# A change to a kernel

A Trainium2 kernel in Tile for eight cores. Each change is traced through the code before it is run; then its result is given, and at the end why.

## The inputs

From the reference program:

~~~python
kernel_name = 'mk_xattn_ffn_d1_seqx_r8_073fe8'
~~~

The reference program's inputs, by name, type and shape, before any split over the cores:

~~~text
x: bfloat16 [8, 128, 256]
ctx_512: bfloat16 [8, 128, 64]
L0_xattn_Wq: bfloat16 [256, 256]
L0_xattn_Wkv_expand: bfloat16 [512, 64]
L0_xattn_Wout: bfloat16 [256, 256]
L0_ffn_gate_weight: bfloat16 [8, 256]
L0_ffn_gate_lora_A: bfloat16 [16, 256]
L0_ffn_gate_lora_B: bfloat16 [8, 16]
L0_ffn_gate_up_proj: bfloat16 [8, 256, 256]
L0_ffn_down_proj: bfloat16 [8, 128, 256]
L0_ffn_gup_lora_A: bfloat16 [8, 16, 256]
L0_ffn_gup_lora_B: bfloat16 [8, 256, 16]
L0_ffn_down_lora_A: bfloat16 [8, 16, 128]
L0_ffn_down_lora_B: bfloat16 [8, 256, 16]
~~~

## The kernel

This version passes the check below.

~~~python
import math
from contextlib import ExitStack
import concourse.tile as tile
from concourse import mybir
from concourse.libnrt import (
    PhysicalAddress,
    get_dma_mask_from_physical,
    logical_to_physical_core_id,
)
BF = mybir.dt.bfloat16
F32 = mybir.dt.float32
U32 = mybir.dt.uint32
ALU = mybir.AluOpType
ACTF = mybir.ActivationFunctionType
AX = mybir.AxisListType
NEG = -1.0e30
EPS_HI = 207.0 / 4096.0
def input_shard_spec():
    ax = ("core_a", "core_b", "hbm")
    return {"x": (ax, None, None), "ctx_512": (ax, None, None)}
def kernel(tc, ins, outs):
    nc = tc.nc
    out = outs[0]
    V, S, G, T = nc.vector, nc.scalar, nc.gpsimd, nc.tensor
    with ExitStack() as stack:
        sb = stack.enter_context(tc.sbuf_pool(name="sb", bufs=1))
        ps = stack.enter_context(tc.psum_pool(name="ps", bufs=1))
        def st(shape, dt=BF, name=None):
            return sb.tile(shape, dt, name=name, tag=name)
        def bank(name, tag, dt=F32):
            return ps.tile([128, 512 if dt == F32 else 1024], dt, name=name, tag=tag)
        def mm(o, l, r, start=False):
            T.matmul(o, lhsT=l, rhs=r, start=start, stop=True, skip_group_check=True)
        def evac(eng, o, i):
            if eng is S:
                S.copy(o, i)
            else:
                eng.tensor_copy(o, i)
        x_sb = st([128, 256], name="x_sb")
        ctx_sb = st([128, 64], name="ctx_sb")
        wq_sb = st([128, 2, 256], name="wq_sb")
        wkv_sb = st([128, 4, 64], name="wkv_sb")
        wout_sb = st([128, 2, 256], name="wout_sb")
        gw_sb = st([8, 256], name="gw_sb")
        gA_sb = st([16, 256], name="gA_sb")
        gBT_sb = st([16, 8], name="gBT_sb")
        gup_sb = st([128, 2, 8, 256], name="gup_sb")
        down_sb = st([128, 8, 256], name="down_sb")
        uA_sb = st([128, 256], name="uA_sb")
        uB_sb = st([128, 2, 8, 16], name="uB_sb")
        uBx = st([128, 16, 16], name="uBx")
        dA_sb = st([128, 128], name="dA_sb")
        dB_sb = st([128, 2, 8, 16], name="dB_sb")
        mine = st([128, 256], name="mine")
        every = st([128, 7, 256], name="every")
        ident = st([128, 128], name="ident")
        maskS = st([128, 128], name="maskS")
        maskT = st([128, 128], name="maskT")
        cmat = st([128, 2, 256], name="cmat")
        o256 = st([128, 128], name="o256")
        msk = st([128, 2], F32, name="msk")
        msk2 = st([128, 2], F32, name="msk2")
        iota8 = st([128, 2, 8], F32, name="iota8")
        mhalf = st([128, 1], F32, name="mhalf")
        epc = st([128, 2], name="epc")
        eps = st([128, 1], F32, name="eps")
        vE = st([128, 16, 17], name="vE")
        dAp = st([128, 1152], name="dAp")
        ENG = mybir.EngineType
        with tc.manual_schedule():
            def ld(o, i, slow=False):
                nc.sync.dma_start(out=o, in_=i, allow_slow_non_contiguous=slow)
            ld(x_sb[:], ins["x"][0])
            ld(wkv_sb[:].rearrange("p c l -> p (c l)"), ins["L0_xattn_Wkv_expand"][:, :].rearrange("(p c) l -> p (c l)", p=128))
            ld(wq_sb[:], ins["L0_xattn_Wq"][:, :].rearrange("(c p) h -> p c h", p=128))
            ld(ctx_sb[:], ins["ctx_512"][0])
            ld(wout_sb[:], ins["L0_xattn_Wout"][:, :].rearrange("(c p) h -> p c h", p=128))
            ld(uA_sb[:], ins["L0_ffn_gup_lora_A"][:, :, :].rearrange("e r h -> (e r) h"))
            ld(dA_sb[:], ins["L0_ffn_down_lora_A"][:, :, :].rearrange("e r i -> (e r) i"))
            ld(uBx[:], ins["L0_ffn_gup_lora_B"][:, :, :].rearrange("e (c p) r -> p (e c) r", p=128), slow=True)
            for c in range(2):
                ld(dB_sb[:, c], ins["L0_ffn_down_lora_B"][:, c * 128:(c + 1) * 128, :].rearrange("e p r -> p e r"), slow=True)
            ld(down_sb[:, 6:8], ins["L0_ffn_down_proj"][6:8].rearrange("e i h -> i e h"))
            for hc in range(2):
                ld(gup_sb[:, hc], ins["L0_ffn_gate_up_proj"][:, hc * 128:(hc + 1) * 128, :].rearrange("e p o -> p e o"))
            ld(down_sb[:, 0:6], ins["L0_ffn_down_proj"][0:6].rearrange("e i h -> i e h"))
            S.preload_act_table_set("natural_log_exp_and_others")
            wz = st([128, 128], name="wz")
            V.memset(wz[:], 0.0)
            V.memset(ident[:], 1.0)
            V.memset(maskS[:], 0.0)
            V.memset(maskT[:], 0.0)
            G.affine_select(out=ident[:], in_=ident[:], pattern=[[-1, 128]], compare_op=ALU.is_equal, fill=0.0, base=0, channel_multiplier=1)
            G.affine_select(out=maskS[:], in_=maskS[:], pattern=[[-1, 128]], compare_op=ALU.is_ge, fill=NEG, base=0, channel_multiplier=1)
            G.affine_select(out=maskT[:], in_=maskT[:], pattern=[[1, 128]], compare_op=ALU.is_ge, fill=NEG, base=0, channel_multiplier=-1)
            V.memset(eps[:], 1e-5)
            V.memset(mhalf[:], -0.5)
            V.memset(epc[:, 0:1], EPS_HI)
            V.memset(epc[:, 1:2], 16.0 * math.sqrt(1e-5) - EPS_HI)
            V.memset(vE[:, :, 16:17], 1.0)
            V.memset(o256[:], 1.0 / 256.0)
            for e2 in range(2):
                V.tensor_reduce(out=msk[:, e2:e2 + 1], in_=ident[:].rearrange("p (b e d) -> p e b d", e=2, d=16)[:, e2], axis=AX.XY, op=ALU.add)
            V.memset(cmat[:], -1.0 / 256.0)
            V.tensor_scalar_mul(msk2[:], msk[:], 2.0)
            G.dma_start(out=gw_sb[:], in_=ins["L0_ffn_gate_weight"][:, :])
            G.dma_start(out=gA_sb[:], in_=ins["L0_ffn_gate_lora_A"][:, :])
            G.dma_start(out=gBT_sb[:], in_=ins["L0_ffn_gate_lora_B"][:, :].rearrange("e r -> r e"), allow_slow_non_contiguous=True)
            G.iota(iota8[:], pattern=[[0, 2], [1, 8]], base=0, channel_multiplier=0, allow_small_or_imprecise_dtypes=True)
            G.affine_select(out=cmat[:], in_=cmat[:], pattern=[[128, 2], [-1, 256]], compare_op=ALU.not_equal, fill=255.0 / 256.0, base=0, channel_multiplier=1)
            G.memset(every[:].bitcast(F32), 0.0)
            G.memset(dAp[:].bitcast(F32), 0.0)
            dAm = st([128, 2, 128], name="dAm")
            G.memset(dAm[0:96].bitcast(F32), 0.0)
            gB2 = st([16, 8], name="gB2")
            G.tensor_scalar(out=gB2[:], in0=gBT_sb[:], scalar1=2.0, scalar2=None, op0=ALU.mult)
            cstack = ExitStack()
            cc = cstack.enter_context(tc.collective(replica_groups=[list(range(8))], shared_outs=[every[:]], sems=1))
            bc4 = lambda t: t[:].unsqueeze(1).to_broadcast([128, 4, 128])
            pS, pT = {}, {}
            def warm(o, n):
                for _ in range(n):
                    mm(o, ident[:], ident[:], start=True)
            for j in range(3):
                pS[j] = bank(f"pS{j}", f"s{j}")
                mm(pS[j][:], ident[:], bc4(maskS), start=True)
            pw = bank("p_warm", "m0")
            warm(pw[:, 0:128], 2)
            bs1 = st([128, 6], F32, name="bs1")
            mv1 = st([128, 2], F32, name="mv1")
            lv1 = st([128, 1], F32, name="lv1")
            rs1 = st([128, 1], F32, name="rs1")
            nmean = st([128, 1], name="nmean")
            xc = st([128, 256], name="xc")
            pmean = st([128, 1], name="pmean")
            nb16 = st([128, 1], F32, name="nb16")
            ctxT = st([64, 128], name="ctxT")
            WkT = st([64, 256], name="WkT")
            WvT = st([64, 256], name="WvT")
            WqT = st([128, 2, 256], name="WqT")
            xn = st([128, 256], name="xn")
            xnT = st([128, 256], name="xnT")
            V.bn_stats(out=bs1[:], in_=x_sb[:])
            V.bn_aggr(out=mv1[:], in_=bs1[:])
            S.activation(out=lv1[:], in_=mv1[:, 1:2], func=ACTF.Ln, bias=eps[:])
            S.activation(out=rs1[:], in_=lv1[:], func=ACTF.Exp, scale=-0.5)
            V.tensor_scalar_mul(nmean[:], mv1[:, 0:1], -1.0)
            V.tensor_scalar(out=xc[:], in0=x_sb[:], scalar1=mv1[:, 0:1], scalar2=None, op0=ALU.subtract)
            p_kv = bank("p_kv", "m1", BF)
            for c in range(4):
                T.transpose(p_kv[0:64, c * 128:128 + c * 128], wkv_sb[:, c], ident[:])
            wv = p_kv[0:64, 0:512].rearrange("p (c n) -> p n c", c=4)
            for a in range(2):
                evac(S, WkT[:, a * 128:(a + 1) * 128].rearrange("q (r n c) -> q r n c", r=4, n=8, c=4), wv[:, 0:64].rearrange("q (r a n) c -> q a r n c", r=4, a=2)[:, a])
            V.tensor_scalar(out=xn[:], in0=x_sb[:], scalar1=mv1[:, 0:1], scalar2=rs1[:], op0=ALU.subtract, op1=ALU.mult)
            V.tensor_scalar_mul(pmean[:], nmean[:], -1.0)
            V.tensor_scalar_mul(nb16[:], nmean[:], 1.0 / 16.0)
            p_wq = [bank("p_wq0", "t1", BF), bank("p_wq1", "s3", BF)]
            p_x = bank("p_x", "t0", BF)
            def wqT(hc):
                for oc in range(2):
                    T.transpose(p_wq[hc][:, oc * 128:(oc + 1) * 128], wq_sb[:, oc, hc * 128:(hc + 1) * 128], ident[:])
            T.transpose(p_wq[0][0:64, 512:640], ctx_sb[:], ident[:])
            wqT(0)
            wqT(1)
            for hc in range(2):
                T.transpose(p_x[:, hc * 128:(hc + 1) * 128], xn[:, hc * 128:(hc + 1) * 128], ident[:])
            for hc in range(2):
                T.transpose(p_kv[:, 512 + hc * 128:640 + hc * 128], uA_sb[:, hc * 128:(hc + 1) * 128], ident[:])
            for hc in range(2):
                evac((V, S)[hc], WqT[:, hc].rearrange("p (a r x) -> p a r x", a=2, r=4), p_wq[hc][:, 0:256].rearrange("p (r a x) -> p a r x", r=4, a=2))
            evac(V, ctxT[:], p_wq[0][0:64, 512:640])
            evac(V, xnT[:], p_x[:, 0:256])
            pk = [bank("p_k0", "m0"), bank("p_k1", "s3")]
            for a in range(2):
                mm(pk[a][:, 0:128], WkT[:, a * 128:(a + 1) * 128], ctxT[:], start=True)
            kM = st([128, 2, 2, 128], name="kM")
            for e2 in range(2):
                S.activation(out=kM[:, 0, e2], in_=pk[0][:, 0:128], func=ACTF.Copy, scale=msk[:, e2:e2 + 1])
            V.tensor_tensor(out=kM[:, 1], in0=pk[1][:, 0:128].unsqueeze(1).to_broadcast([128, 2, 128]), in1=msk[:].unsqueeze(2).to_broadcast([128, 2, 128]), op=ALU.mult)
            pq = [bank("p_q0", "t0"), bank("p_q1", "t1")]
            for a in range(2):
                for hc in range(2):
                    mm(pq[a][:, 0:128], WqT[:, hc, a * 128:(a + 1) * 128], xnT[:, hc * 128:(hc + 1) * 128], start=(hc == 0))
            qT = st([128, 2, 128], name="qT")
            for a in range(2):
                evac((S, V)[a], qT[:, a], pq[a][:, 0:128])
            gF = st([128, 2, 8], F32, name="gF")
            gC = st([128, 2, 8], F32, name="gC")
            ghl = st([128, 2, 2, 8], name="ghl")
            gT = st([128, 2, 2, 9], name="gT")
            G.memset(gT[:, 0, :, 8:9], 1.0 / 256.0)
            Wg2 = st([128, 2, 9], name="Wg2")
            p_g0 = p_kv[:].bitcast(F32)[:, 400:416]
            for hc in range(2):
                mm(p_g0[:, hc * 8:hc * 8 + 8], gw_sb[:, hc * 128:(hc + 1) * 128], ident[0:8, 0:8], start=(hc == 0))
                mm(p_g0[:, hc * 8:hc * 8 + 8], gA_sb[:, hc * 128:(hc + 1) * 128], gB2[:])
            T.transpose(p_kv[:, 864:992], dA_sb[:], ident[:])
            evac(V, gF[:].rearrange("p a e -> p (a e)"), p_g0)
            uAT = st([128, 2, 128], name="uAT")
            evac(V, uAT[:].rearrange("p a b -> p (a b)"), p_kv[:, 512:768])
            V.tensor_copy(dAp[:].rearrange("p (e x) -> p e x", x=144)[:, :, 0:16], p_kv[:, 864:992].rearrange("p (e r) -> p e r", r=16))
            evac(G, ghl[:, 0], gF[:])
            G.tensor_tensor(out=ghl[:, 1], in0=gF[:], in1=ghl[:, 0], op=ALU.subtract)
            def dAme(e2):
                G.tensor_scalar(out=dAm[96:128, e2], in0=dA_sb[96:128], scalar1=msk[96:128, e2:e2 + 1], scalar2=None, op0=ALU.mult)
            dAme(0)
            evac(S, WvT[:].rearrange("q (n c) -> q n c", c=4), wv[:, 64:128])
            def t_mask(j, tag):
                pT[j] = bank(f"pT{j}", tag)
                mm(pT[j][:], ident[:], bc4(maskT), start=True)
            pS[3] = bank("pS3", "s3")
            mm(pS[3][:], ident[:], bc4(maskS), start=True)
            for a in range(2):
                for j in range(4):
                    mm(pS[j][:, a * 256:(a + 1) * 256], qT[32 * j:32 * j + 32, a], kM[32 * j:32 * j + 32, a].rearrange("p e k -> p (e k)"))
            negm = st([128, 4, 4], name="negm")
            pj = {}
            def red(j):
                V.tensor_reduce(out=negm[:, j], in_=pS[j][:].rearrange("p (c k) -> p c k", c=4), axis=AX.X, op=ALU.max, negate=True)
            def madd_exp(j):
                for c in range(4):
                    mm(pT[j][:, c * 128:(c + 1) * 128], negm[:, j, c:c + 1].to_broadcast([128, 128]), ident[:])
                pj[j] = st([128, 4, 128], name=f"P{j}")
                S.activation(out=pj[j][:].rearrange("p c k -> p (c k)"), in_=pT[j][:], func=ACTF.Exp, scale=0.25)
            oN = st([128, 16, 16], name="oN")
            rcp = st([128, 16], F32, name="rcp")
            pO = {}
            def pvmm(j):
                if j % 2 == 0:
                    pO[j // 2] = bank(f"pO{j // 2}", ("m1", "t1")[j // 2])
                for c in range(4):
                    h = 4 * (j % 2) + c
                    mm(pO[j // 2][:, h * 17:(h + 1) * 17], pj[j][:, c], vE[:, 4 * j + c], start=(h == 0))
            def pOv(i):
                return pO[i][:, 0:136].rearrange("p (h d) -> p h d", d=17)
            def recip(i):
                V.reciprocal(rcp[:, 8 * i:8 * i + 8], pOv(i)[:, :, 16])
            def norm(i):
                V.tensor_tensor(out=oN[:, 8 * i:8 * i + 8], in0=pOv(i)[:, :, 0:16], in1=rcp[:, 8 * i:8 * i + 8].unsqueeze(2).to_broadcast([128, 8, 16]), op=ALU.mult)
            red(0)
            red(1)
            pT[0] = bank("pT0", "m1")
            for j, t in ((1, "t1"), (2, "t0"), (3, "m0")):
                t_mask(j, t)
            for a in range(2):
                for e2 in range(2):
                    for j in range(4):
                        c = a * 2 + e2
                        mm(pT[j][:, c * 128:(c + 1) * 128], kM[32 * j:32 * j + 32, a, e2], qT[32 * j:32 * j + 32, a], start=(j == 0 and c == 0))
            evac(G, uB_sb[:], uBx[:].rearrange("p (e c) r -> p c e r", c=2))
            p_v = bank("p_v", "s0")
            p_g = p_v[:, 400:512]
            madd_exp(0)
            G.affine_select(out=pj[0][:], in_=pj[0][:], pattern=[[0, 4], [1, 128]], compare_op=ALU.is_ge, fill=0.0, base=0, channel_multiplier=-1)
            madd_exp(1)
            mm(p_v[:, 0:256], ctxT[:], WvT[:], start=True)
            red(2)
            madd_exp(2)
            red(3)
            WoC = st([128, 2, 256], name="WoC")
            p_wc = {}
            def wc(a):
                p_wc[a] = bank(f"p_wc{a}", ("s1", "s0")[a])
                for oc in range(2):
                    mm(p_wc[a][:, 0:256], wout_sb[:, oc, a * 128:(a + 1) * 128], cmat[:, oc], start=(oc == 0))
            p_l = bank("p_l", "s2", BF)
            p_gm = p_l[:].bitcast(F32)[:, 448:456]
            for i in range(2):
                for hc in range(2):
                    mm(p_gm, o256[:], ghl[:, i, hc], start=(i == 0 and hc == 0))
            wc(0)
            madd_exp(3)
            evac(V, vE[:, :, 0:16], p_v[:, 0:256].rearrange("p (h d) -> p h d", d=16))
            V.tensor_tensor(out=gC[:], in0=gF[:], in1=p_gm.unsqueeze(1).to_broadcast([128, 2, 8]), op=ALU.subtract)
            evac(G, gT[:, 0, :, 0:8], gC[:])
            G.tensor_tensor(out=gT[:, 1, :, 0:8], in0=gC[:], in1=gT[:, 0, :, 0:8], op=ALU.subtract)
            dAme(1)
            evac(V, WoC[:, 0], p_wc[0][:, 0:256])
            pvmm(0)
            pvmm(1)
            recip(0)
            norm(0)
            dB2 = st([128, 256], name="dB2")
            uB2 = st([128, 2, 256], name="uB2")
            p_b = bank("p_b", "t0", BF)
            for c in range(2):
                T.transpose(p_b[:, c * 128:128 + c * 128], dB_sb[:, c].rearrange("p e r -> p (e r)"), ident[:])
                T.transpose(p_l[:, 256 + c * 128:384 + c * 128], uB_sb[:, c].rearrange("p e r -> p (e r)"), ident[:])
            wc(1)
            S.activation(out=dB2[:], in_=p_b[:, 0:256], func=ACTF.Copy, scale=2.0)
            evac(S, WoC[:, 1], p_wc[1][:, 0:256])
            S.preload_act_table_set("silu_and_others")
            def uB(e2):
                V.tensor_scalar(out=uB2[:, e2], in0=p_l[:, 256:512], scalar1=msk2[:, e2:e2 + 1], scalar2=None, op0=ALU.mult)
            uB(0)
            pvmm(2)
            p_oT0 = bank("p_oT0", "m0", BF)
            p_s = bank("p_s", "s1", BF)
            plg = p_s[:].bitcast(F32)[:, 500:509]
            p_g2 = p_s[:].bitcast(F32)[:, 400:418]
            oT = st([128, 2, 128], name="oT")
            xT = st([128, 256], name="xT")
            pvmm(3)
            px = bank("px", "s3")
            mm(px[:, 0:256], ident[:], x_sb[:], start=True)
            for i in range(2):
                mm(px[:, 256:257], ident[:], epc[:, i:i + 1])
            mm(px[:, 256:257], ident[:], pmean[:])
            T.transpose(p_oT0[:, 0:128], oN[:, 0:8].rearrange("p h d -> p (h d)"), ident[:])
            for hc in range(2):
                T.transpose(p_s[:, 256 + hc * 128:384 + hc * 128], x_sb[:, hc * 128:(hc + 1) * 128], ident[:])
            px2a = bank("px2a", "t0")
            mm(px2a[:, 0:128], xc[:, 0:128], ident[:], start=True)
            recip(1)
            norm(1)
            evac(V, oT[:, 0], p_oT0[:, 0:128])
            uB(1)
            Dm = st([128, 2, 256], name="Dm")
            Dl = st([128, 2, 256], name="Dl")
            p_d = bank("p_d", "m1")
            for a in range(2):
                for oc in range(2):
                    w = wout_sb[:, oc, a * 128:(a + 1) * 128]
                    mm(p_g2[:, a * 9:a * 9 + 9], w, gT[:, 0, oc], start=(a == 0 and oc == 0))
            mm(p_d[:, 0:256], dAm[:, 0], dB2[:], start=True)
            T.transpose(p_s[:, 0:128], oN[:, 8:16].rearrange("p h d -> p (h d)"), ident[:])
            mm(p_d[:, 256:512], dAm[:, 1], dB2[:])
            def x2mm(a):
                for hc in range(2):
                    mm(px2[hc][:, 0:128], WoC[:, a, hc * 128:(hc + 1) * 128], oT[:, a])
                mm(px[:, 0:256], oT[:, a], WoC[:, a])
            px2 = [px2a, bank("px2b", "t1")]
            mm(px2[1][:, 0:128], xc[:, 128:256], ident[:], start=True)
            x2mm(0)
            evac(V, oT[:, 1], p_s[:, 0:128])
            evac(V, xT[:], p_s[:, 256:512])
            evac(V, Wg2[:].rearrange("p a e -> p (a e)"), p_g2)
            x2mm(1)
            for hc in range(2):
                for i in range(2):
                    mm(plg[:, 0:8], xT[:, hc * 128:(hc + 1) * 128], gT[:, i, hc, 0:8], start=(hc == 0 and i == 0))
            for a in range(2):
                mm(plg, oT[:, a], Wg2[:, a])
            x2T = st([128, 2, 128], name="x2T")
            evac(S, x2T[:, 0], px2[0][:, 0:128])
            evac(V, x2T[:, 1], px2[1][:, 0:128])
            sq = st([128, 257], name="sq")
            ve2 = st([128, 1], F32, name="ve2")
            rs2 = st([128, 1], F32, name="rs2")
            mx = st([128, 8], F32, name="mx")
            ix = st([128, 8], U32, name="ix")
            dz = st([128, 1], F32, name="dz")
            th = st([128, 1], F32, name="th")
            m12 = st([128, 2, 8], F32, name="m12")
            msd = st([128, 2, 8], F32, name="msd")
            wt = st([128, 8], F32, name="wt")
            mh = st([128, 1], name="mh")
            mean2 = st([128, 1], F32, name="mean2")
            x2h = st([128, 128], F32, name="x2h")
            S.activation(out=sq[:], in_=px[:, 0:257], func=ACTF.Square, scale=1.0 / 16.0, bias=nb16[:], accum_out=ve2[:])
            G.tensor_tensor(out=rs2[:], in0=ve2[:], in1=mhalf[:], op=ALU.pow)
            V.max(out=mx[:], in_=plg[:, 0:8])
            V.max_index(out=ix[:], in_max=mx[:], in_values=plg[:, 0:8])
            V.tensor_scalar(out=dz[:], in0=mx[:, 0:1], scalar1=mx[:, 1:2], scalar2=0.5, op0=ALU.subtract, op1=ALU.mult)
            V.tensor_copy(mean2[:], plg[:, 8:9])
            V.tensor_tensor(out=m12[:], in0=iota8[:], in1=ix[:, 0:2].unsqueeze(2).to_broadcast([128, 2, 8]), op=ALU.is_equal)
            V.tensor_tensor(out=msd[:, 0], in0=m12[:, 0], in1=m12[:, 1], op=ALU.add)
            V.tensor_tensor(out=msd[:, 1], in0=m12[:, 0], in1=m12[:, 1], op=ALU.subtract)
            G.tensor_scalar(out=msd[:], in0=msd[:], scalar1=rs2[:], scalar2=0.5, op0=ALU.mult, op1=ALU.mult)
            evac(G, mh[:], mean2[:])
            V.tensor_scalar(out=x2h[:], in0=px[:, 128:256], scalar1=mean2[:], scalar2=None, op0=ALU.add)
            pm = px2[0][:, 256:384]
            for hc in range(2):
                mm(pm, uAT[:, hc], x2T[:, hc], start=(hc == 0))
            mT = st([128, 128], name="mT")
            evac(S, mT[:], pm)
            pgs = [bank(f"pg{q}", t) for q, t in enumerate(("s0", "s1", "t1", "m0"))]
            pu0 = bank("pu0", "s2")
            def gup(q, hc, start=False):
                w = gup_sb[:, hc, 2 * q:2 * q + 2]
                if q:
                    mm(pgs[q][:], x2T[:, hc], w.rearrange("p e o -> p (e o)"), start=start)
                else:
                    mm(pgs[0][:, 0:256], x2T[:, hc], w[:, :, 0:128], start=start)
                    mm(pu0[:, 0:256], x2T[:, hc], w[:, :, 128:256], start=start)
            gup(0, 0, True)
            gup(0, 1)
            mm(pgs[0][:, 0:256], mT[0:32], uB2[0:32, :, 0:128])
            for q in range(1, 4):
                mm(pgs[q][:], mT[32 * q:32 * q + 32], uB2[32 * q:32 * q + 32].rearrange("p e o -> p (e o)"), start=True)
            mm(pu0[:, 0:256], mT[0:32], uB2[0:32, :, 128:256])
            def dm(e2):
                evac(S, Dl[:, e2], p_d[:, e2 * 256:(e2 + 1) * 256])
                G.tensor_tensor(out=Dm[:, e2], in0=Dl[:, e2], in1=down_sb[:, 6 + e2], op=ALU.add)
            for q in (1, 2):
                for hc in range(2):
                    gup(q, hc)
            gup(3, 0)
            sg, hw, ph, hT = {}, {}, {}, {}
            def silu(q):
                sg[q] = st([128, 2, 128], name=f"sg{q}")
                g = pgs[q][:].rearrange("p (e c i) -> p e c i", e=2, c=2)[:, :, 0] if q else pgs[0][:, 0:256].rearrange("p (e i) -> p e i", e=2)
                S.activation(out=sg[q][:], in_=g, func=ACTF.Silu, scale=rs2[:])
            tags = ("t0", "t0", "s0", "s0", "s1", "s2", "s0", "t1")
            pz = None
            def gate(e):
                q, e2 = divmod(e, 2)
                if e2 == 0:
                    hw[q] = st([128, 2, 128], name=f"hw{q}")
                    hT[q] = st([128, 2, 128], name=f"hT{q}")
                V.scalar_tensor_tensor(out=hw[q][:, e2], in0=sg[q][:, e2], scalar=wt[:, e:e + 1], in1=pgs[q][:, e2 * 256 + 128:e2 * 256 + 256] if q else pu0[:, e2 * 128:e2 * 128 + 128], op0=ALU.mult, op1=ALU.mult)
            def tr(e):
                q, e2 = divmod(e, 2)
                if e2 == 0 or q >= 2:
                    ph[e] = bank(f"ph{e}", tags[e], BF)
                else:
                    ph[e] = ph[e - 1]
                o = 0 if q >= 2 else e2 * 128
                T.transpose(ph[e][:, o:o + 128], hw[q][:, e2], ident[:])
            def hTe(e, n=1):
                q, e2 = divmod(e, 2)
                evac(S, hT[q][:, e2:e2 + n].rearrange("p e t -> p (e t)"), ph[e][:, 0:n * 128])
            def z(e):
                mm(pz, dAp[:, e * 128:(e + 1) * 128], hT[e // 2][:, e % 2], start=(e == 0))
            def d(e):
                w = down_sb[:, e] if e < 6 else Dm[:, e - 6]
                mm(py[:, 0:128], hT[e // 2][:, e % 2], w[:, 128:256], start=(e == 0))
                mm(px[:, 0:128], hT[e // 2][:, e % 2], w[:, 0:128])
            dm(0)
            S.activation(out=th[:], in_=dz[:], func=ACTF.Tanh, scale=rs2[:])
            silu(0)
            V.scalar_tensor_tensor(out=wt[:], in0=msd[:, 1], scalar=th[:], in1=msd[:, 0], op0=ALU.mult, op1=ALU.add)
            dm(1)
            silu(1)
            for e in range(2):
                gate(e)
                tr(e)
            gup(3, 1)
            silu(2)
            mm(px[:, 0:128], ident[:], mh[:].to_broadcast([128, 128]))
            py = bank("py", "m1")
            hTe(0, 2)
            for e in (2, 3):
                gate(e)
                tr(e)
            silu(3)
            pz = ph[0][:].bitcast(F32)[:, 256:384]
            z(0)
            z(1)
            d(0)
            hTe(2, 2)
            gate(4)
            tr(4)
            d(1)
            hTe(4)
            gate(5)
            tr(5)
            hTe(5)
            z(2)
            z(3)
            d(2)
            gate(6)
            tr(6)
            hTe(6)
            z(4)
            z(5)
            zT = st([128, 128], name="zT")
            gate(7)
            tr(7)
            hTe(7)
            evac(V, zT[:], pz)
            d(3)
            d(4)
            d(5)
            d(6)
            mm(py[:, 0:128], zT[:], dB2[:, 128:256])
            mm(px[:, 0:128], zT[:], dB2[:, 0:128])
            d(7)
            V.tensor_tensor(out=mine[:, 128:256], in0=py[:, 0:128], in1=x2h[:], op=ALU.add)
            evac(S, mine[:, 0:128], px[:, 0:128])
            n_in = 0
            for arm in tc.SwitchCoreId([mybir.EngineType.Pool], n=128):
                rank = arm.logical % 8
                dst = logical_to_physical_core_id(arm.logical - rank, arm.node_id_4)
                if rank:
                    cc.remote_dma(every[:, rank - 1], mine[:], remote_sem=cc.sems[0], pid=dst % 8, routing_id=PhysicalAddress.from_phys(dst).rid, dma_engine_mask=get_dma_mask_from_physical(arm.pa.phys, dst))
                else:
                    n = 0
                    for r in range(1, 8):
                        src = logical_to_physical_core_id(arm.logical + r, arm.node_id_4)
                        n += bin(get_dma_mask_from_physical(src, dst)).count("1")
                    cc.wait_entry_barrier(synchronizes=[every[:]])
                    cc.wait_inc(cc.sems[0], n, acquire=[every[:]])
            cstack.close()
        nc.sync.dma_start(out=out[0], in_=mine[:])
        nc.sync.dma_start(out=out[1:8].rearrange("r p f -> p r f"), in_=every[:])
~~~

## The check

Each version is built for the chip and then run in the instruction-level simulator with its race detector on. The run must end, and the outputs must be finite and agree with the reference within bounds. A version can fail by a data race, a semaphore race, a deadlock, NaN or inf, wrong values, a read of memory that it has not written, or a refusal by the build. The simulator fills memory that was never written with NaN and refuses most reads of bytes that still belong to an earlier tile. Tile gives a tile its slot at its first write; tiles of one tag take their slots in the order in which the code first writes them, while other ready work may be reordered; a deadlock over slots is found when the kernel is built.

## Change 1, to the kernel above

~~~diff
--- before.py
+++ after.py
@@ -195,11 +195,9 @@
             for hc in range(2):
                 mm(p_g0[:, hc * 8:hc * 8 + 8], gw_sb[:, hc * 128:(hc + 1) * 128], ident[0:8, 0:8], start=(hc == 0))
                 mm(p_g0[:, hc * 8:hc * 8 + 8], gA_sb[:, hc * 128:(hc + 1) * 128], gB2[:])
-            T.transpose(p_kv[:, 864:992], dA_sb[:], ident[:])
             evac(V, gF[:].rearrange("p a e -> p (a e)"), p_g0)
             uAT = st([128, 2, 128], name="uAT")
             evac(V, uAT[:].rearrange("p a b -> p (a b)"), p_kv[:, 512:768])
-            V.tensor_copy(dAp[:].rearrange("p (e x) -> p e x", x=144)[:, :, 0:16], p_kv[:, 864:992].rearrange("p (e r) -> p e r", r=16))
             evac(G, ghl[:, 0], gF[:])
             G.tensor_tensor(out=ghl[:, 1], in0=gF[:], in1=ghl[:, 0], op=ALU.subtract)
             def dAme(e2):
@@ -211,6 +209,7 @@
                 mm(pT[j][:], ident[:], bc4(maskT), start=True)
             pS[3] = bank("pS3", "s3")
             mm(pS[3][:], ident[:], bc4(maskS), start=True)
+            mm(pS[3][:, 0:8], ident[0:32], wz[0:32, 0:8])
             for a in range(2):
                 for j in range(4):
                     mm(pS[j][:, a * 256:(a + 1) * 256], qT[32 * j:32 * j + 32, a], kM[32 * j:32 * j + 32, a].rearrange("p e k -> p (e k)"))
@@ -255,6 +254,8 @@
             G.affine_select(out=pj[0][:], in_=pj[0][:], pattern=[[0, 4], [1, 128]], compare_op=ALU.is_ge, fill=0.0, base=0, channel_multiplier=-1)
             madd_exp(1)
             mm(p_v[:, 0:256], ctxT[:], WvT[:], start=True)
+            p_dA = p_v[:].bitcast(BF)[:, 864:992]
+            T.transpose(p_dA, dA_sb[:], ident[:])
             red(2)
             madd_exp(2)
             red(3)
@@ -276,6 +277,7 @@
             evac(G, gT[:, 0, :, 0:8], gC[:])
             G.tensor_tensor(out=gT[:, 1, :, 0:8], in0=gC[:], in1=gT[:, 0, :, 0:8], op=ALU.subtract)
             dAme(1)
+            V.tensor_copy(dAp[:].rearrange("p (e x) -> p e x", x=144)[:, :, 0:16], p_dA.rearrange("p (e r) -> p e r", r=16))
             evac(V, WoC[:, 0], p_wc[0][:, 0:256])
             pvmm(0)
             pvmm(1)
~~~

### Trace

1. Hunk by hunk.
- Hunk 1 drops the `dA_sb` transpose into `p_kv` (tag m1, bf16 columns 864:992) and the V copy from there into `dAp`.
- Hunk 2 adds `mm(pS[3][:, 0:8], ident[0:32], wz[0:32, 0:8])` into the bank of tag s3.
- Hunk 3 views `p_v` (tag s0) as bf16 and transposes `dA_sb` into columns 864:992.
- Hunk 4 puts the copy into `dAp` after `dAme(1)`, reading `p_dA`.

2. Hunk 1: does any reader still want the removed `p_kv` columns? The remaining readers are the `WkT` and `WvT` evacuations (0:512), `uAT` (512:768) and `gF` through float32 columns 400:416, which are bf16 columns 800:832. None touches 864:992. `pT[0]`, next in m1, now waits on fewer accessors, so no wait loses its producer.

3. Hunk 3: does the view fit? `p_v` is 512 float32 columns, 2048 bytes, or 1024 bf16 columns. Columns 864:992 are bytes 1728 to 1984, float32 columns 432:496. The value matmul writes 0:256, bytes 0 to 1024. `p_g`, columns 400:512, is defined but never used in the printed code. The two regions are disjoint.

4. Does the transpose's flag behaviour hurt `p_v`? The Trainium skill's PSUM page says a 2-byte transpose clears the bank's written bits, not the data, and never accumulates. The value product is one matmul with `start=True`, finished with its accumulation, and no later matmul adds into `p_v`. The 128 bf16 outputs start at byte 1728, a multiple of 4, with unit step and even count, so each pair is an aligned word. `ctxT` occupies 64 rows and the transpose all 128, so the transpose shares row groups with the matmul before it. Input, identity and output are all bf16.

5. Hunk 4: who reads and releases s0? V does `evac(V, vE...)` from 0:256, later the copy from `p_dA`, then `evac(V, WoC[:, 0]...)`. The next tenant is `p_wc1`, first written in `wc(1)`, which the code issues after `pvmm(0)`, `pvmm(1)` and the four `p_b`/`p_l` transposes. The copy precedes it in the code and needs the transpose, already issued on TensorE ahead of `madd_exp(2)`. No cycle forms: V waits on an earlier T instruction, and `wc(1)` on an earlier V one.

6. Is `dAp` ready for `z`? `G.memset(dAp...)` comes early; the copy fills columns 0:16 of each 144-wide group, eight groups, 1152 columns. The first reader is `z(0)`, far later. The copy is bf16 PSUM to SBUF, legal on V.

7. Hunk 2: are the operands written and legal? `wz` is set by `V.memset(wz[:], 0.0)`, `ident` by memset and affine_select. Contraction is 32, output 128 by 8. `start` is False after the mask matmul set the bits of the whole bank, so zeros are added. Numerically it is neutral.

8. Which row tiles write s3? By hand: the mask matmul uses rows 0 to 127. The new one uses rows 0 to 31, row tile 0. Then for a=0: j=0 uses rows 0:32 into `pS[0]`; j=1 rows 32:64 into `pS[1]`; j=2 rows 64:96 into `pS[2]`; j=3 rows 96:128, row tile 3, into `pS[3]`, columns 0:256. For a=1, j=3 writes 256:512. Before the change each bank `pS[j]` had only row tile j besides the full-height mask.

9. Does something order the row-tile-0 write against the row-tile-3 write? Both output all 128 partitions, so they meet in every quadrant of one bank, and columns 0:8 overlap. The Trainium skill's PSUM page says different row tiles may not access one bank at once, that software must synchronise them, and that it measured a collision at four or more columns; this write has eight. Its TensorE page describes matmuls in distinct row groups as concurrent, a few nanoseconds apart. Tile gives two TensorE instructions queue order only, which does not cover row tiles.

10. Do the intervening instructions close it? The j=0 matmul shares row tile 0 with the new one, but j=3 does not share rows with j=0, 1 or 2. A wait on `qT` or `kM` may delay the stream, yet those waits are on S and V and say nothing of the new matmul's completion. The V reduction of `pS[3]` comes only afterwards. No printed line closes it.

11. Weighing: the `p_dA` move holds. The unordered pair in s3 is the one fault found, met at the first j=3 score matmul. Small size and three matmuls between leave some chance that it goes unreported. The forecast is a PSUM bank conflict between row tiles, counted as a data race.

Verdict before the run: it fails with a data race (chance of passing: 29 in 100).

### Result

The version failed with a data race.

~~~text
concourse.bass_interp.WorkerRaceCondition: Worker process crashed during simulation: 1 (exit code 1), 2 (exit code 1), 3 (exit code 1), 4 (exit code 1), 5 (exit code 1), 6 (exit code 1), 7 (exit code 1), 8 (exit code 1)
Worker 1 raised bass_rust.PsumBankConflict: PSUM bank conflict (core 0): PE WRITE(pS3_274) and the earlier PE WRITE(pS3_274) both use PSUM bank 6, partitions 0-31, and nothing orders them: the earlier instruction is PE instruction #60 and engine PE is only synchronized with PE instructions through #44. PSUM collision: two Tensor Engine matmuls from different row tiles (stationary operands at SBUF partitions 0 and 96, tiling mode 32x128) write the same PSUM bank quadrant (partitions 0-127 and 0-127) without ordering. The PE array runs different row tiles of one tiling mode concurrently; on trn2 [cut]
Prior Instruction I-276 :  PE Matmult out=[dt.float32@pS3_274_set:[[512, 128], [1, 8]]] in=[dt.bfloat16@wz_147_set:[[128, 32], [1, 8]], dt.bfloat16@ident_117_set:[[128, 32], [1, 128]]] start_tensor_calc=False stop_tensor_calc=True tile_size=(32, 128) tile_position=(0, 0) ldweights=False  layer=timed_kernel
Current Instruction I-280 :  PE Matmult out=[dt.float32@pS3_274_set:[[512, 128], [1, 256]]] in=[dt.bfloat16@kM_244_set+49152:[[512, 32], [1, 256]], dt.bfloat16@qT_254_set+24576:[[256, 32], [1, 128]]] start_tensor_calc=False stop_tensor_calc=True tile_size=(32, 128) tile_position=(96, 0) ldweights=False  layer=timed_kernel
Prior Instruction Traceback:
File "kernel.py", line 212, in kernel
mm(pS[3][:, 0:8], ident[0:32], wz[0:32, 0:8])
File "kernel.py", line 33, in mm
T.matmul(o, lhsT=l, rhs=r, start=start, stop=True, skip_group_check=True)
~~~

## Trying a fix

Step 9 found it: I-276 writes `pS3_274` columns 0:8 from row tile 0, I-280 from row tile 96, both in bank 6, and PE is synchronized only through #44, before #60. The added line must use `pS[3]`'s own rows, 96:128.

~~~diff
--- before.py
+++ after.py
@@ -210,5 +210,5 @@
             pS[3] = bank("pS3", "s3")
             mm(pS[3][:], ident[:], bc4(maskS), start=True)
-            mm(pS[3][:, 0:8], ident[0:32], wz[0:32, 0:8])
+            mm(pS[3][:, 0:8], ident[96:128], wz[96:128, 0:8])
             for a in range(2):
                 for j in range(4):
~~~

The zero matmul and both j=3 score matmuls now share row tile 96, where queue order suffices. `wz` and `ident` are written on all 128 rows, and zeros still add nothing. No tile or byte is added. The remaining risk is the moved transpose in `p_v`, which the early stop may have hidden; its columns are disjoint and its copy precedes `wc(1)`, so passing is likely. Chance of passing: 93 in 100.

The patched version passed the check.

The run confirms that moving the added matmul to rows 96:128 cures the fault: queue order suffices within one row tile, and no wait is added. It gives up nothing of the change. "The added line must use `pS[3]`'s own rows" is too strong: a full-height product of `ident[:]` and `wz[:, 0:8]`, as in the mask matmul, would likely serve too. The `p_dA` move passed only together with it, and the patched version was not run on a chip.

## Why change 1 failed

The Trainium skill's PSUM page decides it: different row tiles may not access one bank at once, and software must order them. Before the change, the only partial-height writes to each `pS[j]` came from one row tile. A chip is exposed: the page measured error 1004 at four or more float32 columns per matmul, though whether these two overlap in time there was not run.

The trace in hindsight. The forecast was right. Steps 8 to 10 decided it and hold. The doubt in step 11, that three matmuls in between might leave the conflict unreported, is settled: the checker reports it. Steps 3 to 6, which closed the `p_dA` move, are supported by the patched version, which keeps that move. Step 7 is right that adding zeros changes no value; the fault is in where the write runs.

To carry over. When a matmul with fewer than 128 contraction rows is added to a PSUM bank, compare the start partition of its operands with that of the bank's other partial-height matmuls: different row tiles of one tiling mode into one bank × quadrant need an ordering beyond TensorE queue order, even if the values added are zero.
